# A change to a kernel

A Trainium2 kernel in Tile for eight cores. Each change is traced through the code before it is run; then its result is given, and at the end why.

## The inputs

From the reference program:

~~~python
kernel_name = 'mk_seq_preln_d1_jaxref_r8_34bab7'
~~~

The reference program's inputs, by name, type and shape, before any split over the cores:

~~~text
L0_attn_x: bfloat16 [2, 2048, 128]
L0_attn_in_W: bfloat16 [128, 128]
L0_attn_in_b: bfloat16 [128]
L0_attn_log_dt: bfloat16 [128]
L0_attn_C: bfloat16 [128, 32, 2]
L0_attn_log_A_real: bfloat16 [128, 32]
L0_attn_A_imag: bfloat16 [128, 32]
L0_attn_D_skip: bfloat16 [128]
L0_attn_glu_W: bfloat16 [256, 128]
L0_attn_glu_b: bfloat16 [256]
L0_attn_out_W: bfloat16 [128, 128]
L0_attn_out_b: bfloat16 [128]
L0_ffn_router_w: bfloat16 [128, 14]
L0_ffn_rms_w: bfloat16 [14, 128]
L0_ffn_w1: bfloat16 [14, 128, 256]
L0_ffn_w2: bfloat16 [14, 256, 128]
L0_ffn_rms_w_s: bfloat16 [2, 128]
L0_ffn_w1_s: bfloat16 [2, 128, 256]
L0_ffn_w2_s: bfloat16 [2, 256, 128]
~~~

## The kernel

This version passes the check below.

~~~python
from contextlib import ExitStack
import numpy as np
import ml_dtypes
from concourse import bass, mybir
F32 = mybir.dt.float32
BF = mybir.dt.bfloat16
ALU = mybir.AluOpType
AF = mybir.ActivationFunctionType
PI = float(np.pi)
MAGIC = 1.5 * 2.0 ** 23
LN_EPS = 1e-5
RMS_EPS = 1.1920929e-07
EPS = 1e-9
def input_shard_spec():
    c = ("core_a", "core_b", "hbm")
    return {
        "L0_attn_log_dt": (c,),
        "L0_attn_C": (c, None, None),
        "L0_attn_log_A_real": (c, None),
        "L0_attn_A_imag": (c, None),
        "L0_attn_D_skip": (c,),
        "L0_attn_x": (("core_a",), ("core_b", "hbm"), None),
    }
def kernel(tc, ins, outs):
    nc = tc.nc
    I = {k[3:]: v for k, v in ins.items()}
    out = outs[0]
    V, A, P, T, SP = nc.vector, nc.scalar, nc.gpsimd, nc.tensor, nc.sync
    A.preload_act_table_set("natural_log_exp_and_others")
    cb = np.zeros((128, 256), np.float32)
    cb[:, 0:128] = np.eye(128)
    cb[:, 128:256] = np.arange(128)[None, :] >= np.arange(128)[:, None]
    c_bf = nc.inline_tensor(cb.astype(ml_dtypes.bfloat16))
    ET = mybir.EngineType
    with ExitStack() as stack:
        sb = stack.enter_context(tc.sbuf_pool(name="sb", bufs=1))
        ps = stack.enter_context(tc.psum_pool(name="ps", bufs=1))
        stack.enter_context(tc.manual_schedule(engines={ET.PE, ET.Activation, ET.DVE, ET.Pool}))
        def S(shape, dt, name):
            return sb.tile(shape, dt, name=name)
        def PT(shape, dt, name):
            return ps.tile(shape, dt, name=name, tag="t", bufs=2)
        pf_stack = ExitStack()
        pf = pf_stack.enter_context(tc.psum_pool(name="pf", bufs=1))
        def PM(shape, name):
            return pf.tile(shape, F32, name=name, tag="m", bufs=4)
        def tn(name, s=(4,)):
            return S([128] + list(s), F32, name)
        xt = S([128, 4, 128], BF, "xt")
        SP.dma_start(out=xt[:], in_=I["attn_x"][0].rearrange("(p i) d -> p i d", i=4))
        ldt = S([128, 16], BF, "ldt")
        A.dma_start(out=ldt[:], in_=I["attn_log_dt"][:].partition_broadcast(128))
        lar = S([128, 4], BF, "lar")
        SP.dma_start(out=lar[:], in_=I["attn_log_A_real"][:].rearrange("(g h) n -> (h n) g", h=4))
        aim = S([128, 4], BF, "aim")
        A.dma_start(out=aim[:], in_=I["attn_A_imag"][:].rearrange("(g h) n -> (h n) g", h=4))
        Cc = S([128, 4, 2], BF, "Cc")
        cbf = S([128, 256], BF, "cbf")
        SP.dma_start(out=cbf[:], in_=c_bf[:])
        ident = cbf[:, 0:128]
        cmask = cbf[:, 128:256]
        inw = S([128, 128], BF, "inw")
        A.dma_start(out=inw[:], in_=I["attn_in_W"][:])
        SP.dma_start(out=Cc[:], in_=I["attn_C"][:].rearrange("(g h) n t -> (h n) g t", h=4))
        inb = S([1, 128], BF, "inb")
        SP.dma_start(out=inb[:], in_=I["attn_in_b"][:].unsqueeze(0))
        rmsn = S([16, 128], BF, "rmsn")
        SP.dma_start(out=rmsn[0:14, :], in_=I["ffn_rms_w"][:])
        SP.dma_start(out=rmsn[14:16, :], in_=I["ffn_rms_w_s"][:])
        Dbc = S([128, 16], BF, "Dbc")
        SP.dma_start(out=Dbc[:], in_=I["attn_D_skip"][:].partition_broadcast(128))
        w1 = S([128, 16, 256], BF, "w1")
        w2 = S([128, 16, 256], BF, "w2")
        SP.dma_start(out=w1[:, 14:16, :], in_=I["ffn_w1_s"][:].rearrange("e d f -> d e f"))
        SP.dma_start(out=w1[:, 0:14, :], in_=I["ffn_w1"][:].rearrange("e d f -> d e f"))
        mi = S([128, 81], F32, "mi")
        P.iota(mi[:, 0:65], [[1, 65]], base=0, channel_multiplier=0, allow_small_or_imprecise_dtypes=True)
        P.iota(mi[:, 65:81], [[128, 16]], base=0, channel_multiplier=0, allow_small_or_imprecise_dtypes=True)
        ms = S([128, 129], F32, "ms")
        P.iota(ms[:], [[1, 129]], base=-64, channel_multiplier=0, allow_small_or_imprecise_dtypes=True)
        epsb = S([128, 2], F32, "epsb")
        V.memset(epsb[:, 0:1], LN_EPS)
        V.memset(epsb[:, 1:2], -PI / 2)
        mhalf = S([128, 5], F32, "mhalf")
        V.memset(mhalf[:], -0.5)
        ones = S([1, 512], BF, "ones")
        V.memset(ones[:], 1.0)
        onem = S([128, 128], BF, "onem")
        V.memset(onem[:], 1.0 / 128)
        gpad = S([128, 4, 4, 32], BF, "gpad")
        V.memset(gpad[:], 0.0)
        zcs = S([128, 4, 16], F32, "zcs")
        zsn = S([128, 2, 4, 16], F32, "zsn")
        d0 = S([128, 4, 4, 16], F32, "d0")
        Z = S([128, 257], F32, "Z")
        P.memset(zcs[:], 0.0)
        P.memset(zsn[:], 0.0)
        P.memset(d0[:], 0.0)
        P.memset(Z[:, 0:1], 0.0)
        dt = tn("dt")
        for h in range(4):
            A.activation(dt[32 * h:32 * h + 32, :], ldt[32 * h:32 * h + 32, h::4], AF.Exp)
        ear = tn("ear")
        A.activation(ear[:], lar[:], AF.Exp)
        def stats(src, n, name):
            st = S([128, n, 6], F32, name + "_st")
            mv = S([128, n, 2], F32, name + "_mv")
            for i in range(n):
                V.bn_stats(out=st[:, i, :], in_=src[:, i, :])
            for i in range(n):
                V.bn_aggr(out=mv[:, i, :], in_=st[:, i, :])
            return mv
        mv1 = stats(xt, 4, "ln1")
        nal = tn("nal")
        V.tensor_tensor(nal[:], ear[:], dt[:], op=ALU.mult)
        th = tn("th")
        V.scalar_tensor_tensor(th[:], aim[:], 1.0 / (2 * PI), dt[:], op0=ALU.mult, op1=ALU.mult)
        d1, d2, den, rd, pr_, pi_, k1, k2, k3, k4 = (tn(n) for n in ["d1", "d2", "den", "rd", "pr_", "pi_", "k1", "k2", "k3", "k4"])
        P.tensor_tensor(d2[:], aim[:], aim[:], op=ALU.mult)
        P.tensor_tensor(d1[:], ear[:], ear[:], op=ALU.mult)
        P.tensor_tensor(den[:], d1[:], d2[:], op=ALU.add)
        lnv = tn("lnv")
        A.activation(lnv[:], mv1[:, :, 1], AF.Ln, bias=epsb[:, 0:1])
        rs1 = tn("rs1")
        A.activation(rs1[:], lnv[:], AF.Exp, scale=-0.5)
        ep = S([128, 4, 129], F32, "ep")
        for g in range(4):
            A.activation(ep[:, g, :], ms[:], AF.Exp, scale=nal[:, g:g + 1])
        r = tn("r")
        A.activation(r[:], nal[:], AF.Exp, scale=-128.0)
        ex = tn("ex")
        A.activation(ex[:], nal[:], AF.Exp, scale=-1.0)
        ph = S([128, 4, 81], F32, "ph")
        kk = S([128, 4, 81], F32, "kk")
        f = S([128, 2, 4, 81], F32, "f")
        V.tensor_tensor(ph[:], mi[:].unsqueeze(1).to_broadcast([128, 4, 81]), th[:].unsqueeze(2).to_broadcast([128, 4, 81]), op=ALU.mult)
        V.reciprocal(rd[:], den[:])
        V.tensor_scalar(kk[:], ph[:], MAGIC, MAGIC, op0=ALU.add, op1=ALU.subtract)
        inwT = S([128, 128], BF, "inwT")
        V.tensor_tensor(f[:, 0], ph[:], kk[:], op=ALU.subtract)
        xn = S([128, 4, 128], BF, "xn")
        def norm1(i):
            V.tensor_scalar(xn[:, i, :], xt[:, i, :], mv1[:, i, 0:1], rs1[:, i:i + 1], op0=ALU.subtract, op1=ALU.mult)
        norm1(0)
        V.scalar_tensor_tensor(f[:, 1], f[:, 0], -1.0, f[:, 0], op0=ALU.mult, op1=ALU.max)
        for i in range(1, 4):
            norm1(i)
        sc = S([128, 2, 4, 81], F32, "sc")
        TW = 6.2831845
        A.activation(sc[:, 0], f[:, 0], AF.Sin, scale=TW)
        A.activation(sc[:, 1], f[:, 1], AF.Sin, scale=TW, bias=epsb[:, 1:2])
        sn, nc_ = sc[:, 0], sc[:, 1]
        wt_ps = PT([128, 128], BF, "wt_ps")
        T.transpose(wt_ps[:], inw[:], ident)
        V.tensor_copy(inwT[:], wt_ps[:])
        u_ps = PM([128, 512], "u_ps")
        T.matmul(u_ps[:], lhsT=ones[:, 0:128], rhs=inb[:].unsqueeze(1).to_broadcast([1, 4, 128]), start=True, stop=False, skip_group_check=True)
        xnT_ps = PT([128, 512], BF, "xnT_ps")
        for i in range(4):
            T.transpose(xnT_ps[:, 128 * i:128 * i + 128], xn[:, i, :], ident)
        xnT = S([128, 512], BF, "xnT")
        for k in range(2):
            V.tensor_copy(xnT[:].rearrange("d (p i) -> d i p", i=4)[:, 2 * k:2 * k + 2], xnT_ps[:].rearrange("d (i p) -> d i p", i=4)[:, 2 * k:2 * k + 2])
        for c in range(4):
            T.matmul(u_ps[:, c * 128:(c + 1) * 128], lhsT=xnT[:, c * 128:(c + 1) * 128], rhs=inwT[:], start=False, stop=True, skip_group_check=True)
        us = S([128, 8, 64], BF, "us")
        A.copy(us[:].rearrange("p s (h c) -> p c (s h)", c=4), u_ps[:].rearrange("p (c x) -> p c x", c=4))
        rp = PT([128, 16], BF, "rp")
        T.transpose(rp[:], rmsn[:], ident[0:16, 0:16])
        rms = S([128, 16], F32, "rms")
        A.copy(rms[:], rp[:])
        P.tensor_tensor(pr_[:], ear[:], rd[:], op=ALU.mult)
        P.tensor_tensor(pi_[:], aim[:], rd[:], op=ALU.mult)
        c2 = tn("c2", (4, 2))
        P.tensor_scalar(c2[:], Cc[:], 2.0, 0.0, op0=ALU.mult, op1=ALU.add)
        P.tensor_tensor(k1[:], c2[:, :, 1], pi_[:], op=ALU.mult)
        P.tensor_tensor(k2[:], c2[:, :, 0], pr_[:], op=ALU.mult)
        P.tensor_tensor(k3[:], c2[:, :, 0], pi_[:], op=ALU.mult)
        P.tensor_tensor(k4[:], c2[:, :, 1], pr_[:], op=ALU.mult)
        KC, MC, Mx = (tn(n, (2, 4)) for n in ["KC", "MC", "Mx"])
        P.tensor_tensor(KC[:, 0, :], k1[:], k2[:], op=ALU.subtract)
        P.tensor_tensor(KC[:, 1, :], k3[:], k4[:], op=ALU.add)
        P.tensor_tensor(MC[:], KC[:], ex[:].unsqueeze(1).to_broadcast([128, 2, 4]), op=ALU.mult)
        P.tensor_copy(Mx[:, 0, :], MC[:, 1, :])
        P.tensor_scalar(Mx[:, 1, :], MC[:, 0, :], -1.0, 0.0, op0=ALU.mult, op1=ALU.add)
        nr = tn("nr")
        P.tensor_scalar(nr[:], r[:], -1.0, 0.0, op0=ALU.mult, op1=ALU.add)
        P.tensor_copy(d0[:, :, :, 1:16], r[:].unsqueeze(1).unsqueeze(3).to_broadcast([128, 4, 4, 15]))
        U = S([128, 8, 64], BF, "U")
        Ysend = S([128, 8, 64], BF, "Ysend")
        Yr = S([128, 8, 64], BF, "Yr")
        fin = [S([128, 256], BF, "fin%d" % k) for k in range(2)]
        allo = [S([128, 8, 256], BF, "allo%d" % k) for k in range(2)]
        cc = stack.enter_context(tc.collective(replica_groups=[list(range(8))], shared_outs=[U[:], Yr[:], allo[0][:], allo[1][:]], sems=7))
        s1, s2, s3, *s4 = cc.sems
        Er = S([128, 4, 129], BF, "Fr")
        Ei = S([128, 4, 129], BF, "Fi")
        P.tensor_tensor(Ei[:, :, 0:64], ep[:, :, 0:64], sn[:, :, 64:0:-1], op=ALU.mult)
        w1_, w2_, w3_ = (tn(n, (2, 4)) for n in ["w1_", "w2_", "w3_"])
        Cv = tn("Cv", (3, 4))
        V.tensor_tensor(w1_[:], MC[:], nc_[:, :, 1].unsqueeze(1).to_broadcast([128, 2, 4]), op=ALU.mult)
        V.tensor_tensor(w2_[:], Mx[:], sn[:, :, 1].unsqueeze(1).to_broadcast([128, 2, 4]), op=ALU.mult)
        V.scalar_tensor_tensor(Er[:, :, 0:64], ep[:, :, 0:64], -1.0, nc_[:, :, 64:0:-1], op0=ALU.mult, op1=ALU.mult)
        V.tensor_tensor(w3_[:], w2_[:], w1_[:], op=ALU.subtract)
        V.scalar_tensor_tensor(Er[:, :, 64:129], ep[:, :, 64:129], -1.0, nc_[:, :, 0:65], op0=ALU.mult, op1=ALU.mult)
        V.tensor_tensor(Cv[:, 0:2, :], w3_[:], KC[:], op=ALU.subtract)
        V.scalar_tensor_tensor(Ei[:, :, 64:129], ep[:, :, 64:129], -1.0, sn[:, :, 0:65], op0=ALU.mult, op1=ALU.mult)
        V.tensor_scalar(Cv[:, 2, :], Cv[:, 0, :], -1.0, None, op0=ALU.mult)
        inc = cc.remote_dma_broadcast_einops(U[:], us[:], remote_sem=s1, rearrange="R P S F -> S P R F")
        cc.wait_inc(s1, inc, acquire=[U[:]])
        P.tensor_copy(w2[0:1, 0, 0:1], us[0:1, 0, 0:1])
        P.tensor_copy(w2[0:1, 14, 0:1], us[0:1, 0, 0:1])
        gluw = S([128, 2, 128], BF, "gluw")
        SP.dma_start(out=gluw[:], in_=I["attn_glu_W"][:].rearrange("(t p) d -> p t d", t=2))
        outw = S([128, 128], BF, "outw")
        SP.dma_start(out=outw[:], in_=I["attn_out_W"][:])
        glub = S([128, 2], BF, "glub")
        SP.dma_start(out=glub[:], in_=I["attn_glu_b"][:].rearrange("(k p) -> p k", k=2))
        rtw = S([128, 14], BF, "rtw")
        SP.dma_start(out=rtw[:], in_=I["ffn_router_w"][:])
        outb = S([1, 128], BF, "outb")
        SP.dma_start(out=outb[:], in_=I["attn_out_b"][:].unsqueeze(0))
        SP.dma_start(out=w2[:, 14:16, :], in_=I["ffn_w2_s"][:].rearrange("e (p k) d -> p e (k d)", k=2))
        SP.dma_start(out=w2[:, 0:14, :], in_=I["ffn_w2"][:].rearrange("e (p k) d -> p e (k d)", k=2))
        FT_ps = [PT([128, 4, 128], BF, "FT_ps%d" % k) for k in range(2)]
        FT = [S([128, 4, 128], BF, "FT%d" % k) for k in range(2)]
        for g in range(4):
            T.transpose(FT_ps[0][:, g, :], Er[:, g, 0:128], ident)
        for g in range(4):
            T.transpose(FT_ps[1][:, g, :], Ei[:, g, 0:128], ident)
        wp = PT([128, 3, 128], BF, "wp")
        for k in range(2):
            T.transpose(wp[:, k, :], gluw[:, k, :], ident)
        T.transpose(wp[:, 2, :], outw[:], ident)
        Gr, Gi, t1, t2 = ([S([128, 128], d_, n + str(g)) for g in range(4)] for n, d_ in (("Gr", BF), ("Gi", BF), ("t1", F32), ("t2", F32)))
        for g in range(4):
            P.tensor_scalar(t2[g][:], Ei[:, g, 128:0:-1], Cv[:, 2, g:g + 1], 0.0, op0=ALU.mult, op1=ALU.add)
        for g in range(4):
            A.activation(t1[g][:], Er[:, g, 128:0:-1], AF.Copy, scale=Cv[:, 0, g:g + 1])
            if g == 1:
                A.copy(FT[0][:], FT_ps[0][:])
        A.copy(FT[1][:], FT_ps[1][:])
        for g0 in (0, 2):
            for g in (g0, g0 + 1):
                V.scalar_tensor_tensor(Gr[g][:], Ei[:, g, 128:0:-1], Cv[:, 1, g:g + 1], t1[g][:], op0=ALU.mult, op1=ALU.add)
            for g in (g0, g0 + 1):
                V.scalar_tensor_tensor(Gi[g][:], Er[:, g, 128:0:-1], Cv[:, 1, g:g + 1], t2[g][:], op0=ALU.mult, op1=ALU.add)
        rcs = S([128, 4, 16], F32, "rcs")
        rsn = S([128, 2, 4, 16], F32, "rsn")
        A.mul(zcs[:, :, 1:16], nc_[:, :, 66:81], -1.0)
        A.copy(zsn[:, 1, :, 1:16], sn[:, :, 66:81])
        A.mul(zsn[:, 0, :, 1:16], sn[:, :, 66:81], -1.0)
        rb = r[:].unsqueeze(2).to_broadcast([128, 4, 16])
        nrb = nr[:].unsqueeze(2).to_broadcast([128, 4, 16])
        P.tensor_tensor(rcs[:], nc_[:, :, 65:81], nrb, op=ALU.mult)
        P.tensor_tensor(rsn[:, 0], sn[:, :, 65:81], rb, op=ALU.mult)
        A.mul(rsn[:, 1], rsn[:, 0], -1.0)
        gluwT = S([128, 2, 128], BF, "gluwT")
        A.copy(gluwT[:], wp[:, 0:2, :])
        outwT = S([128, 128], BF, "outwT")
        A.copy(outwT[:], wp[:, 2, :])
        def Uc(ch):
            return U[:].rearrange("p r (h c) -> p r h c", c=4)[:, :, ch, :]
        S_ps = PT([128, 2, 2, 4, 16], F32, "S_ps")
        for ri in range(2):
            for g in range(4):
                for h in range(4):
                    T.matmul(S_ps[32 * h:32 * h + 32, ri, :, g, :], lhsT=FT[ri][:, g, 32 * h:32 * h + 32], rhs=Uc(4 * g + h),
                             start=(ri == 0 and g == 0), stop=True, skip_group_check=True, tile_position=(0, 32 * h))
        DU = S([128, 8, 16, 4], BF, "DU")
        P.tensor_tensor(DU[:], U[:].rearrange("p r (h c) -> p r h c", c=4), Dbc[:].unsqueeze(1).unsqueeze(3).to_broadcast([128, 8, 16, 4]), op=ALU.mult)
        K0 = [S([128, 4, 128], BF, "K0%d" % h) for h in range(4)]
        kps = [PM([128, 4, 128], "kp%d" % h) for h in range(4)]
        for g in range(4):
            for t_, (F_, G_) in enumerate(((Er, Gr), (Ei, Gi))):
                for h in range(4):
                    pr = slice(32 * h, 32 * h + 32)
                    T.matmul(kps[h][:, g, :], lhsT=F_[pr, g, 0:128], rhs=G_[g][pr, :], start=(t_ == 0 and g == 0), stop=(t_ == 1),
                             skip_group_check=True, tile_position=(32 * h, 0))
        def mask_pool(h):
            A.copy(K0[h][:], kps[h][:])
            P.affine_select(K0[h][:], K0[h][:], [[0, 4], [1, 128]], ALU.is_ge, 0.0, base=0, channel_multiplier=-1)
        mask_pool(0)
        mask_pool(1)
        mask_pool(2)
        A.copy(K0[3][:], kps[3][:])
        xp = [ps.tile([128, 2, 128], F32, name="x1_%d" % k, tag="x%d" % k, bufs=1) for k in range(2)]
        def preload(s_, first=False):
            for k in range(2):
                T.matmul(xp[k][:].rearrange("p i d -> p (i d)"), lhsT=ident, rhs=s_[:, 2 * k:2 * k + 2, :].rearrange("p i d -> p (i d)"), start=first, stop=False, skip_group_check=True)
        def preload_t(s_):
            for i in range(4):
                T.matmul(xT[:, 128 * i:128 * i + 128], lhsT=s_[:, i, :], rhs=ident, start=False, stop=False, skip_group_check=True)
        preload(xt, True)
        preload(xn)
        for k in range(2):
            T.matmul(xp[k][:], lhsT=ones[:, 0:128], rhs=outb[:].unsqueeze(1).to_broadcast([1, 2, 128]), start=False, stop=False, skip_group_check=True)
        Sv = S_ps[:].rearrange("p a b g c -> p a b (g c)")
        q1 = S([128, 2, 2, 64], F32, "q1")
        q2 = S([128, 2, 2, 64], F32, "q2")
        V.tensor_tensor(q1[:].rearrange("p a b x -> p (a b) x"), S_ps[:].rearrange("p a b g c -> p (a b) (g c)"),
                        rcs[:].rearrange("p g c -> p (g c)").unsqueeze(1).to_broadcast([128, 4, 64]), op=ALU.mult)
        V.tensor_tensor(q2[:], Sv[:, ::-1], rsn[:].rearrange("p a g c -> p a (g c)").unsqueeze(2).to_broadcast([128, 2, 2, 64]), op=ALU.mult)
        q3 = S([128, 256], F32, "q3")
        V.tensor_tensor(q3[:], q1[:].rearrange("p a b x -> p (a b x)"), q2[:].rearrange("p a b x -> p (a b x)"), op=ALU.add)
        V.tensor_tensor_scan(Z[:, 1:257], d0[:].rearrange("p k g c -> p (k g c)"), q3[:], 0.0, op0=ALU.mult, op1=ALU.add)
        Zv = Z[:, 0:256].rearrange("p (a b x) -> p a b x", a=2, b=2)
        z1 = S([128, 2, 2, 64], F32, "z1")
        z2 = S([128, 2, 2, 64], F32, "z2")
        V.tensor_tensor(z1[:].rearrange("p a b x -> p (a b) x"), Zv.rearrange("p a b x -> p (a b) x"),
                        zcs[:].rearrange("p g c -> p (g c)").unsqueeze(1).to_broadcast([128, 4, 64]), op=ALU.mult)
        V.tensor_tensor(z2[:], Zv[:, ::-1], zsn[:].rearrange("p a g c -> p a (g c)").unsqueeze(2).to_broadcast([128, 2, 2, 64]), op=ALU.mult)
        H = S([128, 2, 2, 4, 16], BF, "H")
        V.tensor_tensor(H[:].rearrange("p a b g c -> p (a b g c)"), z1[:].rearrange("p a b x -> p (a b x)"), z2[:].rearrange("p a b x -> p (a b x)"), op=ALU.add)
        V.tensor_tensor(K0[3][:], K0[3][:], cmask.unsqueeze(1).to_broadcast([128, 4, 128]), op=ALU.mult)
        y_ps = [PM([128, 128], "y_ps%d" % h) for h in range(4)]
        def yo(h, g):
            return y_ps[h][:].rearrange("p (t g) -> p g t", g=4)[:, g, :]
        for h in range(4):
            T.matmul(y_ps[h][:].rearrange("p (r c g) -> p r c g", c=4, g=4), lhsT=ident, rhs=DU[:].rearrange("p r (g h) c -> p h r c g", h=4)[:, h], start=True, stop=False, skip_group_check=True)
        for h in range(4):
            for g in range(4):
                T.matmul(yo(h, g), lhsT=K0[h][:, g, :], rhs=Uc(4 * g + h), start=False, stop=False, skip_group_check=True)
        for t_, (G_, a_) in enumerate(((Gr, 0), (Gi, 1))):
            for g in range(4):
                for h in range(4):
                    pr = slice(32 * h, 32 * h + 32)
                    T.matmul(yo(h, g), lhsT=G_[g][pr, :], rhs=H[pr, a_, :, g, :], start=False, stop=(t_ == 1), skip_group_check=True, tile_position=(32 * h, 0))
        ysv = Ysend[:].rearrange("p s (g h c) -> p h s c g", g=4, h=4)
        for h in range(4):
            A.activation(ysv[:, h], y_ps[h][:].rearrange("p (s c g) -> p s c g", c=4, g=4), AF.Gelu)
        inc = cc.remote_dma_broadcast_einops(Yr[:], Ysend[:], remote_sem=s2, rearrange="R P S F -> S P R F")
        cc.wait_inc(s2, inc, acquire=[Yr[:]])
        A.activation(mhalf[:, 4:5], mhalf[:, 4:5], AF.Sigmoid)
        xf = S([128, 4, 128], F32, "xf")
        for i in range(4):
            V.tensor_scalar(xf[:, i, :], xt[:, i, :], mv1[:, i, 0:1], rs1[:, i:i + 1], op0=ALU.subtract, op1=ALU.mult)
        xl = S([128, 4, 128], BF, "xl")
        P.tensor_tensor(xl[:], xf[:], xn[:], op=ALU.subtract)
        rm_ps = PT([128, 14], F32, "rm_ps")
        T.matmul(rm_ps[:], lhsT=onem[:], rhs=rtw[:], start=True, stop=True)
        rtwc = S([128, 14], F32, "rtwc")
        V.tensor_tensor(rtwc[:], rtw[:], rm_ps[:], op=ALU.subtract)
        for e, eng in [(14, V), (15, V), (0, V), (1, V), (2, V), (3, V), (4, V), (5, V), (9, P), (10, P), (11, P), (12, P), (13, P)]:
            if eng is A:
                A.activation(w1[:, e, :], w1[:, e, :], AF.Copy, scale=rms[:, e:e + 1])
            else:
                eng.tensor_scalar(w1[:, e, :], w1[:, e, :], rms[:, e:e + 1], 1.0, op0=ALU.mult, op1=ALU.mult)
        gl = [PM([128, 2, 256], "gl%d" % k) for k in range(2)]
        xT = PM([128, 512], "xT")
        wdst = [PM([128, 512], "dm")]
        def warm(n, cols=128):
            for _ in range(n):
                T.matmul(wdst[0][:, 0:cols], lhsT=ident, rhs=xnT[:, 0:cols], start=True, stop=True, skip_group_check=True)
        glubf = S([128, 2], F32, "glubf")
        V.tensor_copy(glubf[:], glub[:])
        T.matmul(xT[:], lhsT=outb[:], rhs=ones[:], start=True, stop=False, skip_group_check=True)
        preload_t(xt)
        preload_t(xn)
        warm(4)
        yT_ps = PT([128, 512], BF, "yT_ps")
        for c in range(4):
            T.transpose(yT_ps[:, 128 * c:128 * c + 128], Yr[:].rearrange("p s (h c) -> p c (s h)", c=4)[:, c, :], ident)
        yT, y2, tg, xTs, hh_, hT = ([S([128, 2, 128], d_, n + str(k)) for k in range(2)] for n, d_ in (("yT", BF), ("y2", BF), ("tg", F32), ("xTs", F32), ("hh", BF), ("hT", BF)))
        yTn = yT_ps[:].rearrange("d (p i) -> d i p", i=4)
        def flat(t_):
            return t_[:].rearrange("d i p -> d (i p)")
        V.tensor_copy(yT[0][:], yTn[:, 0:2, :])
        V.tensor_copy(yT[1][:], yTn[:, 2:4, :])
        preload(xl)
        for k in range(2):
            for z in (1, 0):
                T.matmul(gl[k][:, z], lhsT=gluwT[:, z, :], rhs=flat(yT[k]), start=(z == 1), stop=True, skip_group_check=True)
            A.activation(flat(tg[k]), gl[k][:, 1], AF.Sigmoid, bias=glubf[:, 1:2])
            if k == 0:
                preload_t(xl)
        warm(6)
        for k in range(2):
            V.scalar_tensor_tensor(flat(y2[k]), gl[k][:, 0], glubf[:, 0:1], flat(tg[k]), op0=ALU.add, op1=ALU.mult)
            for j in range(2):
                T.matmul(xp[k][:, j, :], lhsT=y2[k][:, j, :], rhs=outwT[:], start=False, stop=False, skip_group_check=True)
            T.matmul(xT[:, 256 * k:256 * k + 256], lhsT=outwT[:], rhs=flat(y2[k]), start=False, stop=True, skip_group_check=True)
        for k in range(2):
            A.copy(flat(xTs[k]), xT[:, 256 * k:256 * k + 256])
        A.activation(mhalf[:, 4:5], mhalf[:, 4:5], AF.Silu)
        for e in (6, 7, 8):
            A.activation(w1[:, e, :], w1[:, e, :], AF.Copy, scale=rms[:, e:e + 1])
        warm(4)
        mv2, ri2, vv = [], [], []
        vr = S([128, 4], F32, "vr")
        for k in range(2):
            mv2.append(stats(xp[k], 2, "ln2%d" % k))
            vv.append(S([128, 2], F32, "vv%d" % k))
            ri2.append(S([128, 2], F32, "ri2%d" % k))
            V.tensor_scalar(vv[k][:], mv2[k][:, :, 1], RMS_EPS * LN_EPS / (1 + RMS_EPS), None, op0=ALU.add)
            V.tensor_scalar(vr[:, 2 * k:2 * k + 2], mv2[k][:, :, 1], LN_EPS, None, op0=ALU.add)
        rr = S([128, 4], F32, "rr")
        P.tensor_tensor(ri2[0][:], vv[0][:], mhalf[:, 0:2], op=ALU.pow)
        P.tensor_tensor(rr[:], vr[:], mhalf[:, 0:4], op=ALU.pow)
        P.tensor_tensor(ri2[1][:], vv[1][:], mhalf[:, 0:2], op=ALU.pow)
        lg = PT([128, 4, 14], F32, "lg")
        for i in range(4):
            T.matmul(lg[:, i, :], lhsT=xTs[i // 2][:, i % 2, :], rhs=rtwc[:], start=True, stop=True)
        hT_ps = [None, None]
        warm(16)
        def norm2(k):
            for j in range(2):
                V.tensor_scalar(hh_[k][:, j, :], xp[k][:, j, :], mv2[k][:, j, 0:1], ri2[k][:, j:j + 1], op0=ALU.subtract, op1=ALU.mult)
        def turn(k):
            hT_ps[k] = PT([128, 2, 128], BF, "hT_ps")
            for j in range(2):
                T.transpose(hT_ps[k][:, j, :], hh_[k][:, j, :], ident)
        norm2(0)
        turn(0)
        m8 = S([128, 4, 8], F32, "m8")
        for i in range(4):
            V.max(m8[:, i, :], lg[:, i, :])
        warm(6)
        sel = S([128, 4, 14], F32, "sel")
        dl, dls, th2, u1 = (S([128, 4, 15], F32, n) for n in ["dl", "dls", "th2", "u1"])
        V.tensor_tensor(dl[:, :, 0:14], lg[:], m8[:, :, 0:1].to_broadcast([128, 4, 14]), op=ALU.subtract)
        V.tensor_tensor(sel[:], lg[:], m8[:, :, 1:2].to_broadcast([128, 4, 14]), op=ALU.is_ge)
        V.tensor_tensor(dl[:, :, 14:15], m8[:, :, 1:2], m8[:, :, 0:1], op=ALU.subtract)
        V.tensor_copy(hT[0][:], hT_ps[0][:])
        V.tensor_tensor(dls[:], dl[:], rr[:].unsqueeze(2).to_broadcast([128, 4, 15]), op=ALU.mult)
        SHUF = 8
        GATE_DMA = [(0, 8, 14), (1, 0, 6), (1, 6, 14)]
        gb = {}
        for e in range(0, SHUF, 2):
            t_ = S([128, 2, 256], BF, "gs%d" % e)
            gb[0, e] = (t_, 0)
        gd = []
        for n, (k, e0, e1) in enumerate(GATE_DMA):
            gd.append(S([128, e1 - e0, 256], BF, "gd%d" % n))
            for e in range(e0, e1, 2):
                gb[k, e] = (gd[n], e - e0)
        gT = [S([128, 256], BF, "gT%d" % k) for k in range(2)]
        gscr = [nc.dram_tensor("gscr%d" % k, [14, 256], BF) for k in range(2)]
        def gates_a():
            A.activation(th2[:], dls[:], AF.Tanh, scale=0.5)
            norm2(1)
            V.tensor_scalar(u1[:], th2[:], -1.0, 1.0, op0=ALU.mult, op1=ALU.add)
            V.reciprocal(u1[:], u1[:])
            ee = S([128, 4, 15], F32, "ee")
            es = S([128, 4, 14], F32, "es")
            V.scalar_tensor_tensor(ee[:], th2[:], 1.0, u1[:], op0=ALU.add, op1=ALU.mult)
            zz, e2, dn = tn("zz"), tn("e2"), tn("dn")
            V.tensor_reduce(zz[:], ee[:, :, 0:14], axis=mybir.AxisListType.X, op=ALU.add)
            V.tensor_scalar(e2[:], ee[:, :, 14], 1.0, None, op0=ALU.add)
            V.scalar_tensor_tensor(dn[:], zz[:], EPS, e2[:], op0=ALU.mult, op1=ALU.add)
            V.tensor_tensor(es[:], ee[:, :, 0:14], sel[:], op=ALU.mult)
            V.reciprocal(dn[:], dn[:])
            V.tensor_tensor(gpad[:, :, :, 0:14], es[:].unsqueeze(2).to_broadcast([128, 4, 4, 14]), dn[:].unsqueeze(2).unsqueeze(3).to_broadcast([128, 4, 4, 14]), op=ALU.mult)
        def gates_b():
            gT_ps = PT([128, 4, 128], F32, "gT_ps")
            for i in range(4):
                T.matmul(gT_ps[:, i, :], lhsT=gpad[:, i].rearrange("p q e -> p (q e)"), rhs=ident, start=True, stop=True)
            for k in range(2):
                V.tensor_copy(gT[k][:], gT_ps[:, 2 * k:2 * k + 2, :].rearrange("p i t -> p (i t)"))
                SP.dma_start(out=gscr[k][:, :], in_=gT[k][0:14, :])
                if k == 0:
                    shuffle(0)
                    gate(1)
            for n, (k, e0, e1) in enumerate(GATE_DMA):
                SP.dma_start(out=gd[n][:], in_=gscr[k][e0:e1, :].partition_broadcast(128))
        def shuffle(e):
            t_ = gb[0, e][0]
            for j in range(2):
                V.stream_shuffle(t_[:, j, :].bitcast(F32), gT[0][:].bitcast(F32), [e + j] * 32)
        routed = [(2 * j, 2 * j + 1) for j in range(7)]
        pairs = [(14, 15)] + routed + routed + [(14, 15)]
        acts, gated = {}, set()
        def up(m):
            k, n = divmod(m, 8)
            hk = flat(hT[k])
            h1 = ph1.tile([128, 2, 2, 256], F32, name="h1", tag="h", bufs=2)
            for j, e in enumerate(pairs[m]):
                for z in range(2):
                    T.matmul(h1[:, j, z], lhsT=w1[:, e, z::2], rhs=hk, start=True, stop=True)
            act = acts[m] = sb.tile([128, 2, 2, 256], BF, name="act", tag="act", bufs=16)
            if m == 15:
                for j in range(2):
                    A.activation(act[:, j], h1[:, j], AF.Silu)
            else:
                A.activation(act[:], h1[:], AF.Silu)
        def gate(m):
            k, n = divmod(m, 8)
            ea, eb = pairs[m]
            if ea == 14 or m in gated:
                return
            gated.add(m)
            if k == 0 and 0 < ea < SHUF:
                shuffle(ea)
            t_, o_ = gb[k, ea]
            V.tensor_tensor(acts[m][:], acts[m][:], t_[:, o_:o_ + 2, :].unsqueeze(2).to_broadcast([128, 2, 2, 256]), op=ALU.mult)
        def down(m):
            k, n = divmod(m, 8)
            gate(m)
            act = acts.pop(m)
            for j, e in enumerate(pairs[m]):
                for z in range(2):
                    for i in range(2):
                        T.matmul(xp[k][:, i, :], lhsT=act[:, j, z, 128 * i:128 * i + 128], rhs=w2[:, e, 128 * z:128 * z + 128], start=False, stop=(n == 7 and j == 1 and z == 1), skip_group_check=True)
        def store(k):
            if k == 0:
                A.copy(fin[k][:], xp[k][:].rearrange("p i d -> p (i d)"))
            else:
                V.tensor_copy(fin[k][:, 0:128], xp[k][:, 0, :])
                A.copy(fin[k][:, 128:256], xp[k][:, 1, :])
            if k == 0:
                inc = cc.remote_dma_broadcast_einops(allo[0][:], fin[0][:], remote_sem=s3, repeat="R P F -> S P R F")
                cc.wait_inc(s3, inc, acquire=[allo[0][:]])
                SP.dma_start(out=ov[0], in_=allo[0][:])
                return
            sl = [slice(32 * q, 32 * q + 32) for q in range(4)]
            incs = [cc.remote_dma_broadcast_einops(allo[1][sl[q]], fin[1][sl[q], :], remote_sem=s4[q], repeat="R P F -> S P R F") for q in range(4)]
            for q in range(4):
                cc.wait_inc(s4[q], incs[q], acquire=[allo[1][sl[q]]])
                (SP, A)[q % 2].dma_start(out=ov[1][sl[q]], in_=allo[1][sl[q]])
        ov = out[:].rearrange("b (r p k i) d -> k p (b r) (i d)", r=4, p=128, k=2, i=2)
        pf_stack.close()
        ph1 = stack.enter_context(tc.psum_pool(name="ph1", bufs=1))
        plan = ("ga u0 u1 t1 u2 u3 gb d0 u4 u5 u6 d1 u7 d2 u8 d3 u9 d4 u10 d5 d6 d7 s0 u11 u12 d8 u13 d9 u14 d10 u15 d11 d12 d13 d14 d15 s1").split()
        for p_ in plan:
            if p_ == "t1":
                turn(1)
                V.tensor_copy(hT[1][:], hT_ps[1][:])
            elif p_ == "ga":
                gates_a()
            elif p_ == "gb":
                gates_b()
            else:
                {"u": up, "d": down, "s": store, "t": turn, "w": warm}[p_[0]](int(p_[1:]))
                if p_[0] == "u" and int(p_[1:]) >= 4:
                    gate(int(p_[1:]) - 2)
                    gate(int(p_[1:]) - 1)
~~~

## The check

Each version is built for the chip and then run in the instruction-level simulator with its race detector on. The run must end, and the outputs must be finite and agree with the reference within bounds. A version can fail by a data race, a semaphore race, a deadlock, NaN or inf, wrong values, a read of memory that it has not written, or a refusal by the build. The simulator fills memory that was never written with NaN and refuses most reads of bytes that still belong to an earlier tile. Tile gives a tile its slot at its first write; tiles of one tag take their slots in the order in which the code first writes them, while other ready work may be reordered; a deadlock over slots is found when the kernel is built.

## Change 1, to the kernel above

~~~diff
--- before.py
+++ after.py
@@ -290,7 +290,7 @@
                 T.matmul(xp[k][:].rearrange("p i d -> p (i d)"), lhsT=ident, rhs=s_[:, 2 * k:2 * k + 2, :].rearrange("p i d -> p (i d)"), start=first, stop=False, skip_group_check=True)
         def preload_t(s_):
             for i in range(4):
-                T.matmul(xT[:, 128 * i:128 * i + 128], lhsT=s_[:, i, :], rhs=ident, start=False, stop=False, skip_group_check=True)
+                T.matmul(xT[i // 2][:, 128 * (i % 2):128 * (i % 2) + 128], lhsT=s_[:, i, :], rhs=ident, start=False, stop=False, skip_group_check=True)
         preload(xt, True)
         preload(xn)
         for k in range(2):
@@ -341,20 +341,22 @@
         T.matmul(rm_ps[:], lhsT=onem[:], rhs=rtw[:], start=True, stop=True)
         rtwc = S([128, 14], F32, "rtwc")
         V.tensor_tensor(rtwc[:], rtw[:], rm_ps[:], op=ALU.subtract)
-        for e, eng in [(14, V), (15, V), (0, V), (1, V), (2, V), (3, V), (4, V), (5, V), (9, P), (10, P), (11, P), (12, P), (13, P)]:
+        for e, eng in [(14, V), (15, V), (0, V), (1, V), (2, V), (3, V), (4, V), (5, V), (6, A), (7, A), (8, A), (9, P), (10, P), (11, P), (12, P), (13, P)]:
             if eng is A:
                 A.activation(w1[:, e, :], w1[:, e, :], AF.Copy, scale=rms[:, e:e + 1])
             else:
                 eng.tensor_scalar(w1[:, e, :], w1[:, e, :], rms[:, e:e + 1], 1.0, op0=ALU.mult, op1=ALU.mult)
-        gl = [PM([128, 2, 256], "gl%d" % k) for k in range(2)]
-        xT = PM([128, 512], "xT")
-        wdst = [PM([128, 512], "dm")]
+        gA, gB, gC = PM([128, 256], "gA"), PM([128, 2, 256], "gB"), PM([128, 256], "gC")
+        gl = [(gB[:, 0], gA[:]), (gC[:], gB[:, 1])]
+        xT = [PM([128, 256], "xT0"), ps.tile([128, 256], F32, name="xT1", tag="t", bufs=2)]
+        wdst = [gA]
         def warm(n, cols=128):
             for _ in range(n):
                 T.matmul(wdst[0][:, 0:cols], lhsT=ident, rhs=xnT[:, 0:cols], start=True, stop=True, skip_group_check=True)
         glubf = S([128, 2], F32, "glubf")
         V.tensor_copy(glubf[:], glub[:])
-        T.matmul(xT[:], lhsT=outb[:], rhs=ones[:], start=True, stop=False, skip_group_check=True)
+        for k in range(2):
+            T.matmul(xT[k][:], lhsT=outb[:], rhs=ones[:, 0:256], start=True, stop=False, skip_group_check=True)
         preload_t(xt)
         preload_t(xn)
         warm(4)
@@ -370,39 +372,37 @@
         preload(xl)
         for k in range(2):
             for z in (1, 0):
-                T.matmul(gl[k][:, z], lhsT=gluwT[:, z, :], rhs=flat(yT[k]), start=(z == 1), stop=True, skip_group_check=True)
-            A.activation(flat(tg[k]), gl[k][:, 1], AF.Sigmoid, bias=glubf[:, 1:2])
+                T.matmul(gl[k][z], lhsT=gluwT[:, z, :], rhs=flat(yT[k]), start=(z + k < 2), stop=True, skip_group_check=True)
+            A.activation(flat(tg[k]), gl[k][1], AF.Sigmoid, bias=glubf[:, 1:2])
             if k == 0:
                 preload_t(xl)
         warm(6)
         for k in range(2):
-            V.scalar_tensor_tensor(flat(y2[k]), gl[k][:, 0], glubf[:, 0:1], flat(tg[k]), op0=ALU.add, op1=ALU.mult)
+            V.scalar_tensor_tensor(flat(y2[k]), gl[k][0], glubf[:, 0:1], flat(tg[k]), op0=ALU.add, op1=ALU.mult)
+            T.matmul(xT[k][:], lhsT=outwT[:], rhs=flat(y2[k]), start=False, stop=True, skip_group_check=True)
             for j in range(2):
                 T.matmul(xp[k][:, j, :], lhsT=y2[k][:, j, :], rhs=outwT[:], start=False, stop=False, skip_group_check=True)
-            T.matmul(xT[:, 256 * k:256 * k + 256], lhsT=outwT[:], rhs=flat(y2[k]), start=False, stop=True, skip_group_check=True)
-        for k in range(2):
-            A.copy(flat(xTs[k]), xT[:, 256 * k:256 * k + 256])
-        A.activation(mhalf[:, 4:5], mhalf[:, 4:5], AF.Silu)
-        for e in (6, 7, 8):
-            A.activation(w1[:, e, :], w1[:, e, :], AF.Copy, scale=rms[:, e:e + 1])
-        warm(4)
-        mv2, ri2, vv = [], [], []
-        vr = S([128, 4], F32, "vr")
+        A.activation(mhalf[:, 4:5], epsb[:, 0:1], AF.Ln)
+        for k in range(2):
+            A.copy(flat(xTs[k]), xT[k][:])
+        warm(8)
+        mv2, ri2, ln2, vv = [], [], [], []
+        rr = S([128, 4], F32, "rr")
         for k in range(2):
             mv2.append(stats(xp[k], 2, "ln2%d" % k))
-            vv.append(S([128, 2], F32, "vv%d" % k))
+            vv.append(S([128, 2, 2], F32, "vv%d" % k))
+            ln2.append(S([128, 2, 2], F32, "lnv2%d" % k))
             ri2.append(S([128, 2], F32, "ri2%d" % k))
-            V.tensor_scalar(vv[k][:], mv2[k][:, :, 1], RMS_EPS * LN_EPS / (1 + RMS_EPS), None, op0=ALU.add)
-            V.tensor_scalar(vr[:, 2 * k:2 * k + 2], mv2[k][:, :, 1], LN_EPS, None, op0=ALU.add)
-        rr = S([128, 4], F32, "rr")
-        P.tensor_tensor(ri2[0][:], vv[0][:], mhalf[:, 0:2], op=ALU.pow)
-        P.tensor_tensor(rr[:], vr[:], mhalf[:, 0:4], op=ALU.pow)
-        P.tensor_tensor(ri2[1][:], vv[1][:], mhalf[:, 0:2], op=ALU.pow)
+            V.tensor_scalar(vv[k][:, 0], mv2[k][:, :, 1], RMS_EPS * LN_EPS / (1 + RMS_EPS), None, op0=ALU.add)
+            V.tensor_scalar(vv[k][:, 1], mv2[k][:, :, 1], LN_EPS, None, op0=ALU.add)
+            A.activation(ln2[k][:], vv[k][:], AF.Ln)
+            for o_, t_ in ((ri2[k][:], 0), (rr[:, 2 * k:2 * k + 2], 1))[::1 - 2 * k]:
+                A.activation(o_, ln2[k][:, t_], AF.Exp, scale=-0.5)
         lg = PT([128, 4, 14], F32, "lg")
         for i in range(4):
             T.matmul(lg[:, i, :], lhsT=xTs[i // 2][:, i % 2, :], rhs=rtwc[:], start=True, stop=True)
         hT_ps = [None, None]
-        warm(16)
+        warm(4)
         def norm2(k):
             for j in range(2):
                 V.tensor_scalar(hh_[k][:, j, :], xp[k][:, j, :], mv2[k][:, j, 0:1], ri2[k][:, j:j + 1], op0=ALU.subtract, op1=ALU.mult)
@@ -415,14 +415,16 @@
         m8 = S([128, 4, 8], F32, "m8")
         for i in range(4):
             V.max(m8[:, i, :], lg[:, i, :])
-        warm(6)
+        warm(8)
         sel = S([128, 4, 14], F32, "sel")
-        dl, dls, th2, u1 = (S([128, 4, 15], F32, n) for n in ["dl", "dls", "th2", "u1"])
+        dl, dls, ee = (S([128, 4, 15], F32, n) for n in ["dl", "dls", "ee"])
         V.tensor_tensor(dl[:, :, 0:14], lg[:], m8[:, :, 0:1].to_broadcast([128, 4, 14]), op=ALU.subtract)
+        V.tensor_tensor(dl[:, :, 14:15], m8[:, :, 1:2], m8[:, :, 0:1], op=ALU.subtract)
+        V.tensor_tensor(dls[:], dl[:], rr[:].unsqueeze(2).to_broadcast([128, 4, 15]), op=ALU.mult)
+        V.tensor_copy(hT[0][:], hT_ps[0][:])
+        A.activation(ee[:], dls[:], AF.Exp)
+        A.activation(mhalf[:, 4:5], ee[:, 0, 14:15], AF.Silu)
         V.tensor_tensor(sel[:], lg[:], m8[:, :, 1:2].to_broadcast([128, 4, 14]), op=ALU.is_ge)
-        V.tensor_tensor(dl[:, :, 14:15], m8[:, :, 1:2], m8[:, :, 0:1], op=ALU.subtract)
-        V.tensor_copy(hT[0][:], hT_ps[0][:])
-        V.tensor_tensor(dls[:], dl[:], rr[:].unsqueeze(2).to_broadcast([128, 4, 15]), op=ALU.mult)
         SHUF = 8
         GATE_DMA = [(0, 8, 14), (1, 0, 6), (1, 6, 14)]
         gb = {}
@@ -437,13 +439,7 @@
         gT = [S([128, 256], BF, "gT%d" % k) for k in range(2)]
         gscr = [nc.dram_tensor("gscr%d" % k, [14, 256], BF) for k in range(2)]
         def gates_a():
-            A.activation(th2[:], dls[:], AF.Tanh, scale=0.5)
-            norm2(1)
-            V.tensor_scalar(u1[:], th2[:], -1.0, 1.0, op0=ALU.mult, op1=ALU.add)
-            V.reciprocal(u1[:], u1[:])
-            ee = S([128, 4, 15], F32, "ee")
             es = S([128, 4, 14], F32, "es")
-            V.scalar_tensor_tensor(ee[:], th2[:], 1.0, u1[:], op0=ALU.add, op1=ALU.mult)
             zz, e2, dn = tn("zz"), tn("e2"), tn("dn")
             V.tensor_reduce(zz[:], ee[:, :, 0:14], axis=mybir.AxisListType.X, op=ALU.add)
             V.tensor_scalar(e2[:], ee[:, :, 14], 1.0, None, op0=ALU.add)
@@ -458,9 +454,10 @@
             for k in range(2):
                 V.tensor_copy(gT[k][:], gT_ps[:, 2 * k:2 * k + 2, :].rearrange("p i t -> p (i t)"))
                 SP.dma_start(out=gscr[k][:, :], in_=gT[k][0:14, :])
-                if k == 0:
-                    shuffle(0)
-                    gate(1)
+            shuffle(0)
+            shuffle(2)
+            norm2(1)
+            gate(1)
             for n, (k, e0, e1) in enumerate(GATE_DMA):
                 SP.dma_start(out=gd[n][:], in_=gscr[k][e0:e1, :].partition_broadcast(128))
         def shuffle(e):
@@ -489,7 +486,7 @@
             if ea == 14 or m in gated:
                 return
             gated.add(m)
-            if k == 0 and 0 < ea < SHUF:
+            if k == 0 and 2 < ea < SHUF:
                 shuffle(ea)
             t_, o_ = gb[k, ea]
             V.tensor_tensor(acts[m][:], acts[m][:], t_[:, o_:o_ + 2, :].unsqueeze(2).to_broadcast([128, 2, 2, 256]), op=ALU.mult)
@@ -520,7 +517,7 @@
         ov = out[:].rearrange("b (r p k i) d -> k p (b r) (i d)", r=4, p=128, k=2, i=2)
         pf_stack.close()
         ph1 = stack.enter_context(tc.psum_pool(name="ph1", bufs=1))
-        plan = ("ga u0 u1 t1 u2 u3 gb d0 u4 u5 u6 d1 u7 d2 u8 d3 u9 d4 u10 d5 d6 d7 s0 u11 u12 d8 u13 d9 u14 d10 u15 d11 d12 d13 d14 d15 s1").split()
+        plan = ("ga u0 u1 gb u2 d0 u3 t1 d1 u4 d2 u5 d3 u6 d4 u7 d5 u8 d6 u9 d7 s0 u10 u11 d8 u12 d9 u13 d10 u14 d11 u15 d12 d13 d14 d15 s1").split()
         for p_ in plan:
             if p_ == "t1":
                 turn(1)
~~~

### Trace

1. Hunks in order.
 - `preload_t` indexes `xT[i // 2]`, two tiles of 256 columns.
 - The w1 scaling list gains (6, A), (7, A), (8, A).
 - PSUM: `gA`, `gB`, `gC`, `xT0` take tag "m" (4 slots). `xT1` joins tag "t" (2 slots). `warm` now writes `gA`.
 - The GLU matmuls use `gl[k][z]` with `start=(z + k < 2)`. The xT matmul precedes the xp ones.
 - A dummy Ln is added, and Ln/Exp on ScalarE replace the GpSimd pow. Warm counts change.
 - `ee` is now an Exp of `dls`, issued before the gates. The tanh chain goes.
 - `norm2(1)` and `shuffle(2)` move into `gates_b`. The `gate` condition becomes `2 < ea`. The plan is reordered.

2. Tag "m". The first writes in code order are xT0 (bias matmul), gA (`warm(4)`), gB (k=0, z=0), gC (k=1, z=0). The four previous tiles are y_ps0..3, each released by its Gelu read. Four tiles on four slots need no further release before `pf_stack.close()`. Then h1 ([128,2,2,256] F32, 4 KiB, two banks) needs these banks back. gA ends with a warm write on PE, gB and gC with the y2 reads and xT0 with the xTs copy. All of these precede u0 and none needs u0.

3. Tag "t" with two slots. The order is now wp, S_ps, rm_ps, xT1, yT_ps, lg, hT_ps(0), gT_ps, hT_ps(1).
 - xT1 needs the S_ps slot, freed by q2 on VectorE, which does not depend on xT1.
 - yT_ps needs rm_ps freed: `V.tensor_tensor(rtwc[:], rtw[:], rm_ps[:]...` stands before the yT copies in V's order and needs only PE's rm_ps.
 - Could lg block while xT1 is alive? lg can take yT_ps's slot, free after the two `V.tensor_copy(yT[..]` lines.
 - hT_ps(0) then needs xT1 freed by `A.copy(flat(xTs[k]), xT[k][:])` at k=1. That waits on the xT[1] matmul, ahead of lg on PE. ScalarE before it has only the sigmoids, the dummy Ln and xTs0.
 - gT_ps takes lg's slot after `sel`, or hT_ps(0)'s after the hT[0] copy, both emitted on V before `ga`. hT_ps(1) gets the other.
 No cycle appears.

4. Written bits in gB. The starts are: k=0 z=1 on gA: 1<2 True; k=0 z=0 on gB[:,0]: 0<2 True; k=1 z=1 on gB[:,1]: 2<2 False; k=1 z=0 on gC: 1<2 True. Does the False one add to stale data? The Trainium skill's PSUM page says a first matmul clears the bits of the whole 2 KiB bank over the quadrants written. gB[:,0] covers 128 partitions, so columns 256..511 have clear bits and the later matmul overwrites. PE matmuls complete in program order, and no other start hits gB between.

5. Does `warm` destroy gate data? `warm(4)` precedes the gA matmul, whose start overwrites. `warm(6)` comes after `A.activation(flat(tg[0]), gl[0][1], ...)`, so it is a write after a read of the same tile and Tile makes it wait. gA's data has no other reader.

6. Bank sharing in gB. V reads gB[:,0] for y2[0] while A may read gB[:,1] for tg[1], with no data dependency. Is this a collision? By Tile's rule, two engines on one bank of one tensor are serialised, reads included. tg[1] is earlier in program order, so y2[0] waits for it. tg[1] needs PE's matmul and `glubf`, both ahead of y2[0], so nothing is circular. PE's gB[:,1] write is likewise before y2[0].

7. xT values. The bias matmul, lhsT [1,128] and rhs `ones[:, 0:256]`, writes 256 columns of each tile with start. `preload_t` for i=0,1 hits xT[0] at 0 and 128; i=3 hits xT[1] at 128. `flat(y2[k])` uses the same (i p) order. `preload_t(xl)` lies between GLU k=0 and k=1, before the closing xT matmul. xTs[k] copies all 256 columns. Correct sums.

8. The added ScalarE work. `rms` is written by `A.copy(rms[:], rp[:])` far earlier, and w1's DMAs are issued at the top of SP's queue, so experts 6..8 are scaled once and the later loop is removed. All 16 experts remain covered: 14, 15, 0..5, 6..8, 9..13.

9. Ln/Exp. `vv[k][:, 0]` and `[:, 1]` are [128,2] slices of a [128,2,2] tile, both written before `A.activation(ln2[k][:], vv[k][:], AF.Ln)`. The arguments are variance plus a positive constant, so they stay positive in practice. At k=0 the list runs forward (ri2, rr[:,0:2]). At k=1 the step is -1, so rr[:,2:4] comes first, then ri2[1]. All four rr columns are written before `dls`. exp(-0.5 ln v) equals the old power -0.5. The dummy Ln puts ln(1e-5) in mhalf column 4 only, and the pow readers of mhalf are gone.

10. `ee`. Formerly (1+tanh(x/2))/(1-tanh(x/2)), which is exp(x); now Exp directly. dl columns 0..13 and 14 are both written before `dls`, since the column-14 line was moved above it. x is at most 0, so nothing overflows. `sel` still reads lg on V before `ga`. `ee` and `sel` are ready for `es`, and no reader of th2 or u1 remains.

11. `gates_b`. Both gT copies, then shuffle(0) and shuffle(2) read gT[0] and write gs0 and gs2, which exist since `range(0, SHUF, 2)` gives 0,2,4,6. `norm2(1)` reads xp[1], mv2[1] and ri2[1], all earlier; xp[1] is next written at d8. gate(1): ea=0, no shuffle, multiplies acts[1], made by u1 before gb. gate(2): ea=2, not shuffled again, gs2 filled. gate(3): ea=4, shuffle(4). gate(4): ea=6. gate(5): ea=8, from gd0.

12. The plan. u0..u15 and d0..d15 each occur once, and every d follows its u. First: u0 u1 gb u2 d0; m=0 has ea=14, no gate. t1 after u3: turn(1) reads hh_[1] from gb, and hT[1] is first used at u8. Middle: u8 calls gate(6), already done, and gate(7), with acts[7] made; at u9, gate(8) returns on ea=14. Last: u15 calls gate(13), gate(14), then d11..d15. s0 follows d7, s1 follows d15. No act is read after its pop, since `gated` returns first.

13. V against PE around gb: V in gates_b waits on gT_ps (PE after u1) and act1 (A after u1). PE's u2 needs an h slot freed by act0, and A needs no V beyond `ee` first. d1 needs gate(1), already queued on V. Acyclic.

14. Legality. The Pool pow lines vanish, and the new PSUM operands go to PE, A and V only. Matmul outputs are 256 fp32 in one bank. `gl` takes slices before the first write, as `ysv` does for Ysend, naming the tile rather than an address. SBUF growth is tens of bytes.

15. Weighing: no fault was found. The riskiest access is the gB[:,1] matmul with start False, closed by `start=(z + k < 2)` being True for gB[:,0] just before it in the same bank. Next is xT1 in the two-slot tag, closed by the xTs copy preceding hT_ps(0). The forecast is a pass.

Verdict before the run: it passes the check (chance of passing: 90 in 100).

### Result

The version passed the check.

## Why change 1 passed

A near version read memory that it had not written, or went out of bounds:

~~~text
concourse.bass_interp.WorkerFailure: Worker process crashed during simulation: 1 (exit code 1), 2 (exit code 1), 3 (exit code 1), 5 (exit code 1), 6 (exit code 1), 7 (exit code 1)
Worker 1 raised RuntimeError: Attempt to read data for psum tensor gB_560 (id: 21) accessed memory that's potentially conflicting with
- y_ps2_471 (line 46, id: 17)
(The other workers' errors are in this exception's `raised`, and on stderr.)
~~~

From that version to this one:

~~~diff
--- before.py
+++ after.py
@@ -373,5 +373,5 @@
         for k in range(2):
             for z in (1, 0):
-                T.matmul(gl[k][z], lhsT=gluwT[:, z, :], rhs=flat(yT[k]), start=(z != k), stop=True, skip_group_check=True)
+                T.matmul(gl[k][z], lhsT=gluwT[:, z, :], rhs=flat(yT[k]), start=(z + k < 2), stop=True, skip_group_check=True)
             A.activation(flat(tg[k]), gl[k][1], AF.Sigmoid, bias=glubf[:, 1:2])
             if k == 0:
~~~

The place most easily broken is the shared bank `gB`, which holds `gl[0][0]` in columns 0..255 and `gl[1][1]` in columns 256..511.

With `start=(z + k < 2)` the four GLU matmuls start True (`gA`), True (`gB[:, 0]`), False (`gB[:, 1]`), True (`gC`). The Trainium skill's PSUM page gives the deciding rule: a starting matmul clears the written bits of its whole 2 KiB bank on the quadrants it writes, and a non-starting one overwrites where the bit is clear. So `gB[:, 0]` opens the bank, and `gB[:, 1]` overwrites without clearing its neighbour.

The near version's `start=(z != k)` gives True, False, False, True. No matmul into `gB` starts, so bits left by earlier tiles decide. `gB` is the third tag "m" tile first written after the y_ps tiles (`xT0`, `gA`, `gB`, `gC`), which agrees with the message naming `gB` and `y_ps2`. The refused access is likely the accumulating read of `gB[:, 0]`: `y_ps2` covers columns 0..127, which `gB[:, 1]` does not reach. On a chip, by that page, the near version would add its product to old y data; not run.

The trace in hindsight. The forecast was right, and step 4 decided it, with the four starts counted correctly.

Step 12 is false: "gate(8) returns on ea=14". `pairs` puts seven routed pairs at 8..14, so `pairs[8]` is (0, 1), and `gate(8)` multiplies `acts[8]` by `gd[1]`. Its "then d11..d15" is false too: the new plan reads `u14 d11 u15 d12`, so `d11` comes before `u15` and only d12..d15 follow it; `acts[11]` was made at u11, so the order stays legal.

Step 14 is false: "SBUF growth is tens of bytes". Per partition, unpadded, vv adds 16 and lnv2 32, while vr drops 16 and th2 with u1 drop 480: a fall of 448.

Step 3 is false: "ScalarE before it has only the sigmoids, the dummy Ln and xTs0". The Gelus and the three w1 scalings also precede it.

Step 10 is false: "the column-14 line was moved above it". It already stood before `dls`; it moved above `sel`.

The pass settles the slot-cycle doubts of steps 2, 3 and 13 for the build.

To carry over. When two matmul outputs are packed into one PSUM bank on the same quadrants, with no memset to 0 first, evaluate the start expression for every loop trip and check that the first matmul issued into that bank on those quadrants starts and that no later one starts there while its neighbour's accumulation is still open.
